# A change to a kernel

A Trainium2 kernel in raw Bass. Each change is traced through the code before it is run; then its result is given, and at the end why.

## The inputs

From the reference program:

~~~python
kernel_name = 'mk_seq_postln_d1_jaxref_r8_4de9b0'
~~~

The reference program's inputs, by name, type and shape:

~~~text
L0_attn_x: float32 [8, 512, 128]
L0_attn_w_qkv: float32 [3072, 128]
L0_attn_w_out: float32 [128, 1024]
L0_attn_b_out: float32 [128]
L0_attn_ln_g: float32 [64]
L0_attn_ln_b: float32 [64]
L0_attn_w1: float32 [16, 64]
L0_attn_b1: float32 [16]
L0_attn_w2: float32 [1, 16]
L0_attn_b2: float32 [1]
L0_ffn_g1: float32 [128]
L0_ffn_Wq: float32 [128, 128]
L0_ffn_Wdkv: float32 [128, 64]
L0_ffn_Wuk: float32 [64, 128]
L0_ffn_Wuv: float32 [64, 128]
L0_ffn_Wo: float32 [128, 128]
L0_ffn_g2: float32 [128]
L0_ffn_gate_w: float32 [128, 8]
L0_ffn_w1: float32 [8, 128, 256]
L0_ffn_w2: float32 [8, 256, 128]
~~~

## The kernel

This version passes the check below. Parts that the changes do not touch are left out, as marked.

~~~python
from contextlib import ExitStack
import numpy as np
import concourse.bass as bass
from concourse import mybir
ALU = mybir.AluOpType
ACT = mybir.ActivationFunctionType
AX = mybir.AxisListType.X
F32 = mybir.dt.float32
F32R = mybir.dt.float32r
BF16 = mybir.dt.bfloat16
NEG_MAX = float(np.finfo(np.float32).min)
ds = bass.ds
B, T, D = 8, 512, 128
P = 128
C = T // P
NC = B * C
H, DH = 16, 64
INNER = H * DH
NI = INNER // P
TOPK = 32
HB = P // TOPK
NH = B // HB
GH = 16
GR0 = 32
LN_EPS = 1e-5
RMS_EPS = 1e-6
MH, MD = 16, 8
LAT = 64
NG = MH // 4
R = 32
SHIFT = 3 * MD
NE, EH = 8, 256
BIG = -1e30
class Chain:
    def __init__(self, eng, sem):
        self.eng, self.sem, self.n, self.base = eng, sem, 0, 0
    def __call__(self, ins):
        self.n += 1
        ins.then_inc(self.sem, 1)
        self.eng.wait_ge(self.sem, self.base + self.n)
def head_at(k):
    return 2 * (k % (H // 2)) + k // (H // 2)
def gated_attention(nc, keep, x, xT, wqkvT, woutT, b_out, ln_g, ln_b, w1gT, b1g, w2gT, b2g):
    X, ident, SR, delta = keep["X"], keep["ident"], keep["SR"], keep["delta"]
    ctx = ExitStack()
    with ctx:
        def sb(name, shape, dt=F32):
            return ctx.enter_context(nc.sbuf_tensor(name, shape, dt))
        def sem(name):
            return ctx.enter_context(nc.semaphore(name))
        idle_q, idle_k = (keep[n][:, :, :, :, :].bitcast(F32).rearrange("p a c h r -> p (a c h r)") for n in ("qs", "ks"))
        XT = sb("XT", [P, B * T])
        WQKV = sb("WQKV", [P, 3 * INNER])
        WOUT, V1 = keep["WOUT"], keep["V1"]
        room = sb("room", [P, 8, T])
# ... lines 56 to 75 left out
        scores, gv, ones512, mask, pos, slot = (idle_q[0:B, T * i:T * i + T] for i in range(6))
# ... lines 77 to 80 left out
        GR = idle_k[:, 0:NC * (2 * TOPK + 1)].rearrange("p (i k) -> p i k", i=NC)
        Xg = sb("Xg", [P, B * TOPK])
        Xc = sb("Xc", [P, B * TOPK])
        xm = sb("xm", [P, B])
        QK = [XT[:, 0:2 * NI * P].rearrange("p (i t) -> p i t", t=P), keep["QK1"]]
        V = [sb("V0", [P, INNER]), V1]
        S0 = room[:, 0, :].rearrange("p (h t) -> p h t", t=TOPK)
        OT = room[:, 2:4, :].rearrange("p k (q t) -> p (k q) t", t=P)
        BDT = room[:, 4:8, :].rearrange("p k (q t) -> p (k q) t", t=P)
        mx = sb("mx", [P, 5, H])
        vmT = sb("vmT", [P, NI, B])
        base = sb("base", [B, D])
        base_all = sb("base_all", [P, B, D])
        bank = [ctx.enter_context(nc.psum_tensor(f"a{i}", [P, 512], F32)) for i in range(8)]
        ld_gate, ld_zero, ld_x, ld_w = sem("ld_gate"), sem("ld_zero"), sem("ld_x"), sem("ld_w")
        ld_xT = [sem(f"ld_xT{j}") for j in range(4)]
        ld_wq = sem("ld_wq")
        zeroed, consts = sem("zeroed"), sem("consts")
        wc_ready, cb_ps = sem("wc_ready"), sem("cb_ps")
        f_ps, f_sb, g_ps, g_used, std_ready, hpre, gelu, sc_ps = (
            sem(n) for n in ("f_ps", "f_sb", "g_ps", "g_used", "std_ready", "hpre", "gelu", "sc_ps"))
        sc_sb, sig, slot_ready, slotT_ps, slotT_sb, sr_ps, sr_sb, gr_ready = (
            sem(n) for n in ("sc_sb", "sig", "slot_ready", "slotT_ps", "slotT_sb", "sr_ps", "sr_sb", "gr_ready"))
        qk1_sb, bdT_zero = sem("qk1_sb"), sem("bdT_zero")
        xs_ps, xs_sb, qk_ps, q_sb, k_sb, v_ps, v_sb, vm_ps, vm_sb, base_ps, base_sb = (
            sem(n) for n in ("xs_ps", "xs_sb", "qk_ps", "q_sb", "k_sb", "v_ps", "v_sb", "vm_ps", "vm_sb", "base_ps", "base_sb"))
        s_ps, m_ready, s_shift, s_exp, em, bdT_ready, o_ps, o_sb, dl_ps, all_sb = (
            sem(n) for n in ("s_ps", "m_ready", "s_shift", "s_exp", "em", "bdT_ready", "o_ps", "o_sb", "dl_ps", "all_sb"))
        ld_next = sem("ld_next")
        wqk_ps, w1_scaled, w1_high = sem("wqk_ps"), sem("w1_scaled"), sem("w1_high")
        dve_own, pool_own, act_own = sem("dve_own"), sem("pool_own"), sem("act_own")
        block = ctx.enter_context(nc.Block())
        @block.sync
        def _(sp):
            sp.dma_start(WQKV[:, 0:INNER], wqkvT[:, 0:INNER]).then_inc(ld_wq, 16)
            sp.dma_start(gcol[0:DH, :], ln_g).then_inc(ld_gate, 16)
            sp.dma_start(gcol[DH:P, :], ln_g).then_inc(ld_gate, 16)
            sp.dma_start(bcol[0:DH, :], ln_b).then_inc(ld_gate, 16)
            sp.dma_start(bcol[DH:P, :], ln_b).then_inc(ld_gate, 16)
            sp.dma_start(b2col[:, :], b2g).then_inc(ld_gate, 16)
            sp.wait_ge(zeroed, 1)
            for k in range(2):
                sp.dma_start(w1raw[DH * k:DH * k + DH, GR0 * k:GR0 * k + GH], w1gT).then_inc(ld_zero, 16)
                for r in range(2):
                    rows = slice(64 * r + GR0 * k, 64 * r + GR0 * k + GH)
# ... lines 126 to 137 left out
        def _(pool):
# ... lines 139 to 155 left out
                               pattern=[[-1, P]], channel_multiplier=1))
            own(pool.affine_select(out=selb[:, :, :], in_=selb[:, :, :], compare_op=ALU.not_equal, fill=1.0, base=0,
                               pattern=[[-1, B], [0, P]], channel_multiplier=1))
            own(pool.affine_select(out=selh[:, :, :], in_=selh[:, :, :], compare_op=ALU.is_ge, fill=0.0, base=0,
                                   pattern=[[1, NH * P]], channel_multiplier=-TOPK))
            own(pool.affine_select(out=selh[:, :, :], in_=selh[:, :, :], compare_op=ALU.is_ge, fill=0.0,
                               base=TOPK - 1, pattern=[[-1, NH * P]], channel_multiplier=TOPK))
            own(pool.iota(iota32[:, :], pattern=[[1, TOPK]], base=0, channel_multiplier=0,
                      allow_small_or_imprecise_dtypes=True))
            for a in range(HB):
                own(pool.iota(rcol[TOPK * a:TOPK * (a + 1), :], pattern=[[0, 1]], base=0, channel_multiplier=1,
                          allow_small_or_imprecise_dtypes=True))
            pool.affine_select(out=keep["tri"][:, :, :], in_=keep["tri"][:, :, :], compare_op=ALU.is_gt, fill=0.0,
                               base=0, pattern=[[1, NE], [-1, NE]], channel_multiplier=0).then_inc(consts, 1)
            pool.wait_ge(consts, 1)
            own(pool.memset(keep["identb"][:, :], 0.0))
            own(pool.memset(keep["maskb"][:, :], 0.0))
            own(pool.affine_select(out=keep["identb"][:, :], in_=keep["identb"][:, :], compare_op=ALU.not_equal,
                               fill=1.0, base=0, pattern=[[-1, P]], channel_multiplier=1))
            for at in (0, T - P):
                tri = keep["maskb"][:, at:at + P]
                own(pool.affine_select(out=tri, in_=tri, compare_op=ALU.is_ge, fill=BIG, base=0, pattern=[[-1, P]],
                                       channel_multiplier=1))
            pool.wait_ge(wc_ready, 2)
            own(pool.memset(keep["va"][:, :, :, :], 0.0))
            own(pool.memset(keep["va"][:, :, :, MD:MD + 1], 1.0))
            own(pool.memset(keep["BDT1"], 0.0))
            pool.wait_ge(gr_ready, 1)
            pool.memset(BDT, 0.0).then_inc(bdT_zero, 1)
            pool.wait_ge(bdT_zero, 1)
            pool.wait_ge(sr_sb, 1)
            own(pool.memset(keep["qs"][:, :, :, :, :].bitcast(F32), 0.0))
            pool.wait_ge(w1_high, 1)
            own(pool.tensor_tensor(keep["w1l"][:, :, :], keep["w1raw"], keep["w1h"][:, :, :].bitcast(F32),
                                   ALU.subtract))
            pool.wait_ge(xs_ps, NH)
            own(pool.memset(keep["ks"][:, :, :, :, :].bitcast(F32), 0.0))
            own(pool.memset(keep["ks"][:, :, :, :, SHIFT:SHIFT + 2].bitcast(F32), 1.0))
            pool.wait_ge(all_sb, 2)
            for b in range(B):
                ts = slice(C * b, C * b + C)
                own(pool.tensor_tensor(X[:, ts, :], X[:, ts, :],
                                       base_all[:, b, :].unsqueeze(1).broadcast_to([P, C, D]), ALU.add))
        @block.tensor
        def _(pe):
# ... lines 201 to 208 left out
            def features(j):
                pe.wait_ge(ld_xT[j], 16)
                if j >= 2:
                    pe.wait_ge(f_sb, 2 * (j - 1))
                for k in range(2):
                    b = 2 * j + k
                    last = mm(bank[j % 2][DH * k:DH * k + DH, :], Wc[:, :], XT[:, T * b:T * b + T],
                              start=True, stop=True)
                last.then_inc(f_ps, 1)
            features(0)
            for j in range(B // 2):
                if j + 1 < B // 2:
                    features(j + 1)
                pe.wait_ge(f_sb, 2 * j + 2)
                i, rows = j // 2, slice(64 * (j % 2), 64 * (j % 2) + 64)
                mm(bank[2 + i][rows, :], w1g[:, :], Fc[:, j % 2, :], start=True, stop=True)
                if j == 2:
                    pe.wait_ge(wc_ready, 2)
                mm(bank[6 + i][rows, :], ones64[:, :], sq[:, j % 2, :], start=True, stop=True).then_inc(g_ps, 1)
            for i in range(NH):
                pe.wait_ge(gelu, i + 1)
                last = mm(bank[0][0:B, :], w2sel[:, i, :], hid[:, i, :], start=(i == 0), stop=(i == NH - 1))
            last.then_inc(sc_ps, 1)
            pe.wait_ge(ld_next, 16 * len(keep["loads"]))
            mm(bank[5][:, 0:2 * D], keep["wd"][:, :], keep["wu"][:, :, :], start=True, stop=True).then_inc(wqk_ps, 1)
            pe.wait_ge(slot_ready, 1)
            pe.wait_ge(sig, 1)
            for c in range(C):
                nc.tensor.transpose(bank[1][:, B * c:B * c + B], slot[:, P * c:P * c + P], ident[0:B, 0:B])
                last = nc.tensor.transpose(bank[1][:, 64 + B * c:64 + B * c + B], gv[:, P * c:P * c + P],
                                           ident[0:B, 0:B])
            last.then_inc(slotT_ps, 1)
            for n in range(NH):
                last = mm(bank[2 + n][:, :], selh[:, n, :], slot[:, :], start=True, stop=True)
            last.then_inc(sr_ps, 1)
            pe.wait_ge(ld_x, 16)
            pe.wait_ge(gr_ready, 1)
            pe.wait_ge(w1_scaled, 1)
            for b in range(B):
                o = (2 * TOPK + 1) * (b % HB)
                for c in range(C):
                    last = mm(bank[4 + b // HB][:, o:o + 2 * TOPK + 1], X[:, C * b + c, :], GR[:, C * b + c, :],
                              start=(c == 0), stop=(c == C - 1))
                if b % HB == HB - 1:
                    last.then_inc(xs_ps, 1)
            def queries_keys(n, banks):
                for g in range(4):
                    for k in range(4):
                        at = P * (4 * g + k)
                        last = mm(banks[g][:, P * k:P * k + P], WQKV[:, at:at + P], Xg[:, P * n:P * n + P],
                                  start=True, stop=True)
                    last.then_inc(qk_ps, 1)
            def values(n, banks):
                for k in range(2):
                    mm(banks[k][:, :], Xc[:, P * n:P * n + P],
                       WQKV[:, 2 * INNER + 512 * k:2 * INNER + 512 * k + 512], start=True, stop=True).then_inc(v_ps, 1)
            pe.wait_ge(xs_sb, 1)
            pe.wait_ge(ld_w, 48)
# ... lines 267 to 285 left out
            for i in range(NI):
                mm(bank[5][0:B, 0:D], vmT[:, i, :], WOUT[:, i, :], start=(i == 0), stop=False)
            mm(bank[5][0:B, 0:D], ones8[:, :], bout[:, :], start=False, stop=True).then_inc(base_ps, 1)
            pe.wait_ge(v_sb, 2)
            queries_keys(1, [bank[k] for k in (2, 3, 6, 7)])
# ... lines 291 to 294 left out
            last.then_inc(base_ps, 1)
            pe.wait_ge(qk1_sb, 2)
            values(1, bank[2:4])
            pe.wait_ge(bdT_ready, 1)
# ... lines 299 to 306 left out
            pe.wait_ge(o_sb, 2)
            pe.wait_ge(qk1_sb, 4)
            for i in range(NI):
                last = mm(bank[6][:, 0:D], OT[:, i, :], WOUT[:, i, :], start=(i == 0), stop=(i == NI - 1))
            last.then_inc(dl_ps, 1)
        @block.scalar
        def _(act):
            A = nc.scalar.activation
# ... lines 315 to 327 left out
            act.wait_ge(sc_sb, 1)
            A(gv[:, :], scores[:, :], ACT.Sigmoid).then_inc(sig, 1)
            wqkv, wgate, wexp2, w1raw = keep["wqkv"], keep["wgate"], keep["wexp2"], keep["w1raw"]
            g1c, g2c = keep["g1c"], keep["g2c"]
# ... lines 332 to 347 left out
            def other_half(g, of):
                act.wait_ge(qk_ps, 4 + g + 1)
                A(QK[1][:, 4 * g:4 * g + 4, :], of[:, :].rearrange("p (k t) -> p k t", k=4), ACT.Copy,
                  scale=DH ** -0.5 if g < 2 else 1.0).then_inc(qk1_sb, 1)
            act.wait_ge(m_ready, 1)
            A(mx[:, 1, :], mx[:, 0, :], ACT.Exp, scale=-1.0).then_inc(em, 1)
# ... lines 354 to 371 left out
        def _(dve):
            V_ = nc.vector
# ... lines 374 to 409 left out
            own(V_.tensor_tensor(pos[:, :], pos[:, :], mask[:, :], ALU.mult))
            V_.tensor_scalar(slot[:, :], pos[:, :], -1.0, None, ALU.add).then_inc(slot_ready, 1)
            dve.wait_ge(slotT_ps, 1)
            V_.tensor_copy(slotT[:, :, :], bank[1][:, 0:B * C].rearrange("p (c b) -> p b c", b=B))
# ... lines 414 to 455 left out
            dve.wait_ge(base_ps, 1)
            V_.tensor_copy(base[:, :], bank[5][0:B, 0:D]).then_inc(base_sb, 1)
            dve.wait_ge(em, 1)
            dve.wait_ge(s_exp, 1)
            own(V_.tensor_reduce(total, S0, AX, ALU.add))
            V_.tensor_tensor(S0, S0, e_.unsqueeze(2).broadcast_to([P, H, TOPK]), ALU.subtract)
            own(V_.scalar_tensor_tensor(out=total, in0=e_, scalar=float(T - TOPK), in1=total, op0=ALU.mult,
                                        op1=ALU.add))
            own(V_.reciprocal(r, total))
            own(V_.tensor_tensor(S0, S0, r.unsqueeze(2).broadcast_to([P, H, TOPK]), ALU.mult))
            dve.wait_ge(bdT_zero, 1)
            for a in range(HB):
                rows = slice(TOPK * a, TOPK * a + TOPK)
                last = V_.transpose(BDT[rows, :, rows], S0[rows, :, :])
            last.then_inc(bdT_ready, 1)
            dve.wait_ge(dl_ps, 1)
            V_.tensor_copy(delta[:, 0, :], bank[6][:, 0:D])
SCORES = [(cs, p) for cs in ((0, 1), (2,), (3,)) for p in (0, 1)]
WEIGHTS = [(kcs, p) for kcs in ((0,), (1,), (2, 3)) for p in (1, 0)]
SCORE_STEPS, WEIGHT_STEPS = len(SCORES), len(WEIGHTS)
SLOTS = NG * WEIGHT_STEPS
AHEAD = 12
HALF = T // 2
SELECT_AT = (2, 4, 6, 6)
VALUE_AT = (3, 5, 6, 7)
ADD_LAG = 2
UNIT_FROM = 12
IN_TURN = ("apply", "half scores", "half outputs", "half delta", "turn", "attnT", "project", "tokensT", "logits", "again", "keys", "queries", "nextT", "qkv", "hidden",
           "down")
BANKS = 3
AT = {
    0: [(0, "shift", 1)],
    1: [(0, "again", 1)],
    2: [(-1, "turn", 0)],
    3: [(-1, "turn", 1), (0, "values", 3)],
    4: [(-1, "turn", 2), (0, "keys", 3)],
    5: [(-1, "turn", 3), (0, "queries", 3)],
    6: [(-1, "attnT", 0), (0, "shift", 2)],
    7: [(-1, "project", 0), (-1, "statistics", 0), (0, "again", 2)],
    8: [(-1, "moments", 0), (-1, "root", 0)],
    9: [(1, "values", 0), (-1, "scale", 0), (-1, "residuals", 0), (1, "keys", 0)],
    10: [(-1, "tokensT", 0), (-1, "split", 0), (1, "queries", 0)],
    11: [(-1, "logits", 0), (-1, "rank", 0)],
    12: [(0, "shift", 3), (-1, "compare", 0)],
    13: [(0, "again", 3), (-1, "count", 0), (-1, "combine", 0), (2, "next", 0)],
    14: [(-2, "norm", 0), (-2, "norm root", 0)],
    15: [(1, "values", 1), (2, "nextT", 0), (-2, "result", 0)],
    16: [(1, "keys", 1)],
    17: [(1, "queries", 1)],
    18: [(1, "shift", 0), (2, "qkv", 0), (2, "parts", 0)],
    19: [(1, "again", 0), (2, "qkv", 1), (2, "parts", 1)],
    20: [(2, "qkv", 2), (2, "parts", 2)],
    21: [(1, "values", 2), (2, "qkv", 3), (2, "parts", 3)],
    22: [(1, "keys", 2)],
    23: [(1, "queries", 2)],
}
START = {}
LATER = {2: (0, 1), 3: (0, 12), 4: (1, 1), 5: (2, 1), 6: (3, 1), 7: (4, 1)}
OTHER_HALF = {(0, 4): [("half scores", 0)], (0, 5): [("half scores", 1)], (0, 6): [("half exponentials", 0)],
              (0, 7): [("half sums", 0)], (0, 8): [("half weights", 0)], (0, 9): [("half turned", 0)],
              (0, 10): [("half turned", 1)], (0, 16): [("half outputs", 0)], (0, 17): [("half outputs", 1)],
              (0, 18): [("half delta", 0)]}
def layer_norm(b, apply, deviations, variances, offset):
    for at, steps in ((apply, ["apply"]), (deviations, ["deviations"]), (variances, ["variances", "first root"]),
                      (offset, ["offset", "normalize"])):
        START.setdefault(at, []).extend((what, b, 0) for what in steps)
layer_norm(0, (-2, 8), (-2, 8), (-2, 8), (-2, 10))
layer_norm(1, (-2, 9), (-2, 9), (-2, 9), (-1, 11))
for b in range(2, B):
    trip, slot = LATER[b]
    layer_norm(b, *((trip, slot + i) for i in range(4)))
for at, steps in OTHER_HALF.items():
    START.setdefault(at, []).extend((what, 0, n) for what, n in steps)
def expert_units():
    units = []
    for e in range(NE):
        upto = 2 * NE if e == NE - 2 else min(2 * NE, 2 * e + 3)
        units += [("hidden", k) for k in range(sum(u[0] == "hidden" for u in units), upto)] + [("down", e)]
    slots = range(UNIT_FROM, UNIT_FROM + SLOTS)
    placed = []
    for slot, (what, n) in zip(slots, units):
        placed.append((slot, what, n))
        if what == "hidden":
            placed.append((slot + 1, "gate", n))
# ... lines 540 to 543 left out
def order_of_trip(b):
    units = expert_units()
    steps = []
    def put(what, of, n):
        if 0 <= of < B:
            steps.append((what, of, n))
    def experts(slot, kinds):
        for at, what, n in units:
            if what in kinds and at % SLOTS == slot:
                put(what, b - 1 - at // SLOTS, n)
    def value(slot):
        for kc, at in enumerate(VALUE_AT):
            g, i = divmod(slot - at, WEIGHT_STEPS)
            if i == 0:
                of, n = divmod(NG * C * b + C * g + kc, NG * C)
                put("value", of, n)
                if kc == C - 1:
                    put("heads", of, n // C)
    def select(slot):
        for kc, at in enumerate(SELECT_AT):
            g, i = divmod(slot - at, WEIGHT_STEPS)
            if i == 0:
                of, n = divmod(NG * C * b + C * g + kc, NG * C)
                put("select", of, n)
    for slot in range(SLOTS):
        n = slot + AHEAD
        select(slot)
        together = len(SCORES[n % SCORE_STEPS][0]) == 2
        if together:
            put("mask", b + n // SLOTS, n % SLOTS)
        put("weight", b, slot)
        put("score", b + n // SLOTS, n % SLOTS)
        if not together:
            put("mask", b + n // SLOTS, n % SLOTS)
        experts(slot, ("gate", "sum", "add"))
        put("maximum", b + n // SLOTS, n % SLOTS)
        value(slot)
        for after, what, k in AT.get(slot, []):
            put(what, b + after, k)
        steps += START.get((b, slot), [])
        experts(slot, ("hidden", "down"))
    return steps
def causal_attention_and_experts(nc, keep, out):
    X, ident, identb, maskb = keep["X"], keep["ident"], keep["identb"], keep["maskb"]
    qs, ks, mhalf, tri, SR, delta = (keep[n] for n in ("qs", "ks", "mhalf", "tri", "SR", "delta"))
    wqkv, wo, va, late = (keep[n] for n in ("wqkv", "wo", "va", "late"))
    WOUT, QK1, V1, S1, BDT1, OT1 = (keep[n] for n in ("WOUT", "QK1", "V1", "S1", "BDT1", "OT1"))
    w1h, w1l, wexp2, wgate = (keep[n] for n in ("w1h", "w1l", "wexp2", "wgate"))
    ctx = ExitStack()
    with ctx:
        def sb(name, shape, dt=F32):
            return ctx.enter_context(nc.sbuf_tensor(name, shape, dt))
        def sem(name):
            return ctx.enter_context(nc.semaphore(name))
        st1, mv1 = sb("st1", [P, C, 6]), sb("mv1", [P, 2, C, 2])
        ve1, rs1 = sb("ve1", [P, 2, 2, C]), sb("rs1", [P, 2, 2, C])
        rv1, off1 = sb("rv1", [P, 2, C]), sb("off1", [P, 2, C])
        xr = sb("xr", [P, C, D])
        xrT = sb("xrT", [P, T])
        qT = sb("qT", [P, 2, T], F32R)
        qT2 = sb("qT2", [P, 2, T], F32R)
        kT = sb("kT", [P, NG, T], F32R)
# ... lines 606 to 610 left out
        attnT = sb("attnT", [P, T])
# ... lines 612 to 624 left out
        before, equal = sb("before", [P, C, NE, NE]), sb("equal", [P, C, NE, NE])
# ... lines 626 to 630 left out
        psS = ctx.enter_context(nc.psum_tensor("psS", [P, 2, 512], F32))
        psW = ctx.enter_context(nc.psum_tensor("psW", [P, 2, 512], F32))
        psV = ctx.enter_context(nc.psum_tensor("psV", [P, 512], F32))
        turns = [ctx.enter_context(nc.psum_tensor(f"turn{k}", [P, 512], F32)) for k in range(BANKS)]
# ... lines 635 to 644 left out
        def bank(*step):
            return turns[bank_of[step][0]]
        def is_full(*step):
            return full[bank_of[step][0]]
        def is_free(*step):
            return free[bank_of[step][0]]
        def wait_full(eng, *step):
            eng.wait_ge(is_full(*step), bank_of[step][1] + 1)
        def wait_free(eng, *step):
            eng.wait_ge(is_free(*step), bank_of[step][1] + 1)
        def wait(eng, name, count):
            if count > 0:
                eng.wait_ge(s[name], count)
        out_v = out.rearrange("b (c p) d -> p (b c) d", p=P)
        block = ctx.enter_context(nc.Block())
        @block.sync
        def _(sp):
            for b in range(B):
                sp.wait_ge(s["out_ready"], b + 1)
                sp.dma_start(out_v[:, C * b:C * b + C, :], outb[:, :, :]).then_inc(s["out_done"], 16)
            sp.wait_ge(s["out_done"], 16 * B)
        @block.gpsimd
        def _(pool):
            own = Chain(pool, s["own_pool"])
            for what, b, n in order:
# ... lines 670 to 674 left out
                elif what == "next":
                    pool.wait_ge(s["x_ready"], b + 1)
                    pool.wait_ge(s["rs1_ready"], b + 1)
                    if b:
                        wait_full(pool, "nextT", b - 1, 0)
                    pool.tensor_tensor(xr[:, :, :], X[:, C * b:C * b + C, :],
                                       rs1[:, b % 2, 1, :].unsqueeze(2).broadcast_to([P, C, D]),
                                       ALU.mult).then_inc(s["xr_ready"], 1)
                elif what == "values":
                    wait_free(pool, "qkv", b, C - 1)
                    wait(pool, "pv_done", C * (NG * (b - 1) + n + 1))
                    pool.tensor_copy(va[:, :, 4 * n:4 * n + 4, 0:MD],
# ... lines 687 to 692 left out
                elif what == "scale":
                    pool.wait_ge(s["r2_ready"], b + 1)
                    if b:
                        wait_full(pool, "tokensT", b - 1, 0)
                    pool.tensor_tensor(t[:, :, :], x2[:, :, :], r2[:, :].unsqueeze(2).broadcast_to([P, C, D]),
                                       ALU.mult).then_inc(s["t_ready"], 1)
                elif what == "residuals":
                    wait_free(pool, "project", b, 0)
                    wait(pool, "out_ready", b - 1)
                    pool.tensor_tensor(acc[:, b % 2, :, :], X[:, C * b:C * b + C, :], x2[:, :, :],
                                       ALU.add).then_inc(s["both_ready"], 1)
                elif what == "select":
# ... lines 705 to 707 left out
                    pool.affine_select(out=blk, in_=blk, compare_op=ALU.is_ge, fill=0.0, base=0,
                                       pattern=[[0, 4], [1, P]], channel_multiplier=-1).then_inc(s["masked"], 1)
                elif what == "add":
                    if n == 0:
# ... lines 712 to 717 left out
                elif what == "norm root":
                    pool.wait_ge(s["ve3_ready"], b + 1)
                    pool.tensor_tensor(rs3[:, :], ve3[:, :], mhalf[:, 0:C], ALU.pow).then_inc(s["rs3_ready"], 1)
        @block.tensor
        def _(pe):
            mm, tr = nc.tensor.matmul, nc.tensor.transpose
            for step in order:
                what, b, n = step
                if what in IN_TURN:
                    into = bank(*step)
                    if bank_of[step][1]:
                        pe.wait_ge(is_free(*step), bank_of[step][1])
                if what == "apply":
                    i, a = divmod(b, HB)
                    rows = slice(TOPK * a, TOPK * a + TOPK)
                    if i:
                        wait_free(pe, "half delta", 0, 0)
                    for c in range(C):
                        last = mm(into[:, D * c:D * c + D], SR[rows, i, P * c:P * c + P], delta[rows, i, :],
                                  start=True, stop=True, tile_position=(TOPK * a, 0))
                    last.then_inc(is_full(*step), 1)
                elif what == "half scores":
                    rows = slice(DH * n, DH * n + DH)
                    for i in range(NI):
                        for a in range(HB):
                            at = slice(TOPK * a, TOPK * a + TOPK)
                            last = mm(into[at, TOPK * i:TOPK * i + TOPK], QK1[rows, i, at], QK1[rows, NI + i, at],
                                      start=True, stop=True, tile_position=(DH * n, TOPK * a))
                    last.then_inc(is_full(*step), 1)
                elif what == "half outputs":
                    pe.wait_ge(s["half_T"], 2)
                    for k in range(H):
                        h = head_at(k)
                        i, rows = h // 2 - 4 * n, slice(DH * (h % 2), DH * (h % 2) + DH)
                        if 0 <= i < 4:
                            last = mm(into[rows, P * i:P * i + P], V1[:, DH * h:DH * h + DH], BDT1[:, k, :],
                                      start=True, stop=True)
                    last.then_inc(is_full(*step), 1)
                elif what == "half delta":
                    for i in range(2):
                        wait_free(pe, "half outputs", 0, i)
                    for i in range(NI):
                        last = mm(into[:, 0:D], OT1[:, i, :], WOUT[:, i, :], start=(i == 0), stop=(i == NI - 1))
                    last.then_inc(is_full(*step), 1)
                elif what == "nextT":
                    pe.wait_ge(s["xr_ready"], b + 1)
                    for c in range(C):
                        last = tr(into[:, P * c:P * c + P], xr[:, c, :], ident[:, :])
                    last.then_inc(is_full(*step), 1)
                elif what == "qkv":
                    if n == 0:
                        wait_free(pe, "nextT", b, 0)
                    mm(into[:, 0:3 * D], xrT[:, P * n:P * n + P], wqkv[:, :], start=True,
                       stop=True).then_inc(is_full(*step), 1)
                elif what in ("keys", "queries", "again"):
                    stack = ks if what == "keys" else qs
                    if what == "again":
                        pe.wait_ge(s["shift_ready"], NG * b + n + 1)
                    elif n == 0:
                        for c in range(C):
                            wait_free(pe, "qkv", b, c)
                    for c in range(C):
                        last = tr(into[:, P * c:P * c + P],
                                  stack[:, b % 2, c, 4 * n:4 * n + 4, :].rearrange("p h r -> p (h r)").bitcast(F32),
                                  ident[:, :])
                    last.then_inc(is_full(*step), 1)
                elif what == "turn":
                    if n == 0:
                        pe.wait_ge(s["oT_sb"], NG * b + NG)
                    for g in range(NG):
                        last = tr(into[:, P * g:P * g + P], oT[:, g, P * n:P * n + P], ident[:, :])
                    last.then_inc(is_full(*step), 1)
                elif what == "attnT":
                    for c in range(C):
                        wait_free(pe, "turn", b, c)
                    for c in range(C):
                        last = tr(into[:, P * c:P * c + P], attn[:, c, :], ident[:, :])
                    last.then_inc(is_full(*step), 1)
                elif what == "project":
                    wait_free(pe, "attnT", b, 0)
                    for c in range(C):
                        last = mm(into[:, D * c:D * c + D], attnT[:, P * c:P * c + P], wo[:, :], start=True,
                                  stop=True)
                    last.then_inc(is_full(*step), 1)
                elif what == "tokensT":
                    pe.wait_ge(s["t_ready"], b + 1)
                    for c in range(C):
                        last = tr(into[:, P * c:P * c + P], t[:, c, :], ident[:, :])
                    last.then_inc(is_full(*step), 1)
                elif what == "logits":
                    wait_free(pe, "tokensT", b, 0)
                    for c in range(C):
                        last = mm(into[:, NE * c:NE * c + NE], tT[:, P * c:P * c + P], wgate[:, :], start=True,
                                  stop=True)
                    last.then_inc(is_full(*step), 1)
                elif what == "hidden":
                    e, k = divmod(n, 2)
                    if n == 0:
                        pe.wait_ge(s["tT_split"], b + 1)
                    for i, (w, v) in enumerate(((w1h, tTh), (w1h, tTl), (w1l, tTh))):
                        last = mm(into[:, :], w[:, e, P * k:P * k + P], v[:, :], start=(i == 0), stop=(i == 2))
                    last.then_inc(is_full(*step), 1)
                elif what == "down":
                    for k in range(2):
                        wait_free(pe, "hidden", b, 2 * n + k)
                    for c in range(C):
                        for k in range(2):
                            last = mm(into[:, D * c:D * c + D], hid[:, n % 2, k, P * c:P * c + P],
                                      wexp2[:, n, k, :], start=(k == 0), stop=(k == 1))
                    last.then_inc(is_full(*step), 1)
                elif what == "score":
                    g, i = divmod(n, SCORE_STEPS)
                    u = NG * b + g
                    cs, p = SCORES[i]
                    if i == 0:
                        wait_free(pe, "queries", b, g)
                        wait_free(pe, "keys", b, g)
                    if len(cs) == 1:
                        wait(pe, "max_ready", SCORE_STEPS * u + i)
# ... lines 837 to 858 left out
                elif what == "weight":
# ... lines 860 to 862 left out
                    if i == 0:
                        wait_free(pe, "again", b, g)
                    wait(pe, "exp_ready", WEIGHT_STEPS * u + i)
                    for i, kc in enumerate(kcs):
# ... lines 867 to 886 left out
        def _(act):
            A = nc.scalar.activation
            for what, b, n in order:
# ... lines 890 to 899 left out
                elif what == "half exponentials":
                    for i in range(2):
                        wait_free(act, "half scores", 0, i)
                    A(mh[:, 1, :], mh[:, 0, :], ACT.Exp, scale=-1.0).then_inc(s["half_em"], 1)
                    A(S1, S1, ACT.Exp).then_inc(s["half_exp"], 1)
                elif what == "half outputs":
                    wait_full(act, "half outputs", 0, n)
                    A(OT1[:, 4 * n:4 * n + 4, :], bank("half outputs", 0, n)[:, :].rearrange("p (k t) -> p k t", k=4),
                      ACT.Copy).then_inc(is_free("half outputs", 0, n), 1)
                elif what == "nextT":
                    A(xrT[:, :], src[:, :], ACT.Copy).then_inc(is_free(what, b, n), 1)
                elif what == "parts":
                    wait_full(act, "qkv", b, n)
                    src = bank("qkv", b, n)
                    q, k = (src[:, D * i:D * i + D].rearrange("p (h m) -> p h m", m=MD).unsqueeze(
# ... lines 915 to 920 left out
                elif what == "attnT":
                    A(attnT[:, :], src[:, :], ACT.Copy).then_inc(is_free(what, b, n), 1)
                elif what == "keys":
                    wait(act, "st_ps", WEIGHT_STEPS * (u - 3))
                    A(kT[:, n, :], src[:, :], ACT.Copy).then_inc(is_free(what, b, n), 1)
                elif what == "queries":
                    wait(act, "s_ps", SCORE_STEPS * (u - 1))
                    A(qT[:, u % 2, :], src[:, :], ACT.Copy).then_inc(is_free(what, b, n), 1)
                elif what == "again":
                    wait(act, "st_ps", WEIGHT_STEPS * (u - 1))
                    A(qT2[:, u % 2, :], src[:, :], ACT.Copy).then_inc(is_free(what, b, n), 1)
                elif what == "tokensT":
                    if b:
                        wait_full(act, "hidden", b - 1, 2 * NE - 1)
                    A(tTh[:, :], src[:, :], ACT.Copy)
                    A(tT[:, :], src[:, :], ACT.Copy).then_inc(is_free(what, b, n), 1)
                elif what == "combine":
                    act.wait_ge(s["lg_shift"], b + 1)
                    A(ex[:, :, :], lgx[:, :, :], ACT.Exp).then_inc(s["lg_exp"], 1)
                elif what == "hidden":
                    if b or n >= 2:
                        before = 2 * NE * b + n - 2
                        wait_free(act, "hidden", before // (2 * NE), before % (2 * NE))
                    wait_full(act, "hidden", b, n)
                    A(tanh[:, n % 2, :], bank("hidden", b, n)[:, :], ACT.Tanh, scale=0.5).then_inc(s["tanh_ready"], 1)
                elif what == "moments":
                    wait_free(act, "project", b, 0)
                    wait(act, "r2_ready", b)
                    for c in range(C):
# ... lines 950 to 958 left out
                elif what == "heads":
                    act.wait_ge(s["pv_done"], C * (u + 1))
                    if n == 0 and b:
                        wait_full(act, "turn", b - 1, C - 1)
                    A(oT[:, n, :], psV[:, :], ACT.Copy).then_inc(s["oT_sb"], 1)
                elif what == "weight":
# ... lines 965 to 971 left out
                    else:
                        into = prob[:, kcs[0], 2 * p:2 * p + 2, P * kcs[0]:T]
                        src = psW[:, :, 0:T - P * kcs[0]]
                    A(into, src, ACT.Exp).then_inc(s["exp_ready"], 1)
        @block.vector
        def _(dve):
            V = nc.vector
            own = Chain(dve, s["own_dve"])
            for what, b, n in order:
                if what == "parts":
# ... lines 982 to 986 left out
                    V.tensor_tensor(ks[:, b % 2, n, :, MD:2 * MD], k, ks[:, b % 2, n, :, 0:MD].bitcast(F32),
                                    ALU.subtract).then_inc(is_free("qkv", b, n), 1)
                elif what == "apply":
                    xb = X[:, C * b:C * b + C, :]
                    wait_full(dve, "apply", b, 0)
                    V.tensor_tensor(xb, xb, bank("apply", b, 0)[:, :].rearrange("p (c d) -> p c d", d=D),
                                    ALU.add).then_inc(is_free("apply", b, 0), 1)
                elif what == "deviations":
                    wait_free(dve, "apply", b, 0)
                    for c in range(C):
                        last = V.bn_stats(st1[:, c, :], X[:, C * b + c, :])
# ... lines 998 to 1013 left out
                elif what == "half scores":
                    heads = slice(NI * n, NI * n + NI)
                    src = bank("half scores", 0, n)[:, 0:NI * TOPK].rearrange("p (k t) -> p k t", t=TOPK)
                    wait_full(dve, "half scores", 0, n)
                    own(V.tensor_reduce(mh[:, 0, heads], src, AX, ALU.max))
                    own(V.tensor_scalar(mh[:, 0, heads], mh[:, 0, heads], 0.0, None, ALU.max))
                    V.tensor_tensor(S1[:, heads, :], src, mh[:, 0, heads].unsqueeze(2).broadcast_to([P, NI, TOPK]),
                                    ALU.subtract).then_inc(is_free("half scores", 0, n), 1)
                elif what == "half sums":
                    dve.wait_ge(s["half_em"], 1)
# ... lines 1024 to 1036 left out
                elif what == "half delta":
                    wait_full(dve, "half delta", 0, 0)
                    V.tensor_copy(delta[:, 1, :], bank("half delta", 0, 0)[:, 0:D]).then_inc(is_free("half delta", 0, 0), 1)
                elif what == "maximum":
                    g, i = divmod(n, SCORE_STEPS)
# ... lines 1042 to 1055 left out
                elif what == "turn":
                    wait_full(dve, "turn", b, n)
                    src = bank("turn", b, n)[:, :].rearrange("p (h r) -> p h r", r=R)
                    own(V.reciprocal(rden[:, n, :], src[:, :, MD]))
                    V.tensor_tensor(attn[:, n, :].rearrange("p (h m) -> p h m", m=MD), src[:, :, 0:MD],
                                    rden[:, n, :].unsqueeze(2).broadcast_to([P, MH, MD]),
                                    ALU.mult).then_inc(is_free("turn", b, n), 1)
                elif what == "statistics":
                    wait_full(dve, "project", b, 0)
                    wait(dve, "both_ready", b)
                    V.tensor_tensor(x2[:, :, :], X[:, C * b:C * b + C, :],
                                    bank("project", b, 0)[:, :].rearrange("p (c d) -> p c d", d=D),
                                    ALU.add).then_inc(is_free("project", b, 0), 1)
                elif what == "split":
                    wait_free(dve, "tokensT", b, 0)
# ... lines 1071 to 1074 left out
                    V.tensor_copy(lg[:, :, :], bank("logits", b, 0)[:, 0:C * NE].rearrange("p (c e) -> p c e", e=NE)
                                  ).then_inc(is_free("logits", b, 0), 1)
# ... lines 1077 to 1130 left out
INPUTS = ["x", "xT", "wqkvT", "woutT", "b_out", "ln_g", "ln_b", "w1gT", "b1g", "w2gT", "b2g"]
def program(nc, ins, out):
    with ExitStack() as ctx:
        def sb(name, shape, dt=F32):
            return ctx.enter_context(nc.sbuf_tensor(name, shape, dt))
        keep = {
            "X": sb("X", [P, NC, D]),
            "qs": sb("qs", [P, 2, C, MH, R], F32R),
            "ks": sb("ks", [P, 2, C, MH, R], F32R),
            "ident": sb("ident", [P, P]),
            "identb": sb("identb", [P, P], BF16),
            "maskb": sb("maskb", [P, T], BF16),
            "tri": sb("tri", [P, NE, NE]),
            "SR": sb("SR", [P, NH, T]),
            "delta": sb("delta", [P, NH, D]),
# ... lines 1146 to 1154 left out
        keep.update(wqkv=sb("wqkv", [P, 3 * D]), wo=sb("wo", [P, D]), wd=sb("wd", [LAT, D]),
                    wu=sb("wu", [LAT, 2, D]), g1c=sb("g1c", [P, 1]))
# ... lines 1157 to 1172 left out
def kernel(**inputs):
# ... lines 1174 to 1202 left out
    for name, v in laid.items():
        arrays[f"in_{name}"] = v = np.ascontiguousarray(v)
        ins[name] = nc.dram_tensor(f"in_{name}", v.shape, mybir.dt.from_np(v.dtype), kind="ExternalInput").ap()
    out = nc.dram_tensor("out", tokens.shape, F32, kind="ExternalOutput").ap()
# ... lines 1207 to 1210 left out
~~~

## The check

Each version is built for the chip and then run in the instruction-level simulator with its race detector on. The run must end, and the outputs must be finite and agree with the reference within bounds. A version can fail by a data race, a semaphore race, a deadlock, NaN or inf, wrong values, a read of memory that it has not written, or a refusal by the build. The simulator fills memory that was never written with NaN and refuses most reads of bytes that still belong to an earlier tile.

## Change 1, to the kernel above

~~~diff
--- before.py
+++ after.py
@@ -31,6 +31,7 @@
 SHIFT = 3 * MD
 NE, EH = 8, 256
 BIG = -1e30
+ROUNDS_FROM = 5
 class Chain:
     def __init__(self, eng, sem):
         self.eng, self.sem, self.n, self.base = eng, sem, 0, 0
@@ -231,6 +232,14 @@
             last.then_inc(sc_ps, 1)
             pe.wait_ge(ld_next, 16 * len(keep["loads"]))
             mm(bank[5][:, 0:2 * D], keep["wd"][:, :], keep["wu"][:, :, :], start=True, stop=True).then_inc(wqk_ps, 1)
+            def unread(count):
+                for i in range(count):
+                    mm(bank[6][:, :], keep["identb"][:, :], keep["maskb"][:, :], start=True, stop=True)
+            for i in range(TOPK // 8):
+                pe.wait_ge(dve_own, ROUNDS_FROM + 2 * i)
+                unread(4)
+            pe.wait_ge(dve_own, ROUNDS_FROM + TOPK // 4)
+            unread(6)
             pe.wait_ge(slot_ready, 1)
             pe.wait_ge(sig, 1)
             for c in range(C):
@@ -241,6 +250,7 @@
             for n in range(NH):
                 last = mm(bank[2 + n][:, :], selh[:, n, :], slot[:, :], start=True, stop=True)
             last.then_inc(sr_ps, 1)
+            unread(10)
             pe.wait_ge(ld_x, 16)
             pe.wait_ge(gr_ready, 1)
             pe.wait_ge(w1_scaled, 1)
@@ -480,7 +490,7 @@
 VALUE_AT = (3, 5, 6, 7)
 ADD_LAG = 2
 UNIT_FROM = 12
-IN_TURN = ("apply", "half scores", "half outputs", "half delta", "turn", "attnT", "project", "tokensT", "logits", "again", "keys", "queries", "nextT", "qkv", "hidden",
+IN_TURN = ("apply", "unread", "half scores", "half outputs", "half delta", "turn", "attnT", "project", "tokensT", "logits", "again", "keys", "queries", "nextT", "qkv", "hidden",
            "down")
 BANKS = 3
 AT = {
@@ -515,6 +525,8 @@
               (0, 7): [("half sums", 0)], (0, 8): [("half weights", 0)], (0, 9): [("half turned", 0)],
               (0, 10): [("half turned", 1)], (0, 16): [("half outputs", 0)], (0, 17): [("half outputs", 1)],
               (0, 18): [("half delta", 0)]}
+UNREAD_AT = ([(-1, slot) for slot in range(SLOTS - AHEAD, SLOTS)] + [(0, slot) for slot in range(SLOTS)] +
+             [(1, slot) for slot in range(UNIT_FROM)])
 def layer_norm(b, apply, deviations, variances, offset):
     for at, steps in ((apply, ["apply"]), (deviations, ["deviations"]), (variances, ["variances", "first root"]),
                       (offset, ["offset", "normalize"])):
@@ -581,6 +593,8 @@
         for after, what, k in AT.get(slot, []):
             put(what, b + after, k)
         steps += START.get((b, slot), [])
+        if (b, slot) in UNREAD_AT:
+            steps.append(("unread", b, slot))
         experts(slot, ("hidden", "down"))
     return steps
 def causal_attention_and_experts(nc, keep, out):
@@ -736,6 +750,9 @@
                         last = mm(into[:, D * c:D * c + D], SR[rows, i, P * c:P * c + P], delta[rows, i, :],
                                   start=True, stop=True, tile_position=(TOPK * a, 0))
                     last.then_inc(is_full(*step), 1)
+                elif what == "unread":
+                    mm(into[:, :], identb[:, :], maskb[:, :], start=True, stop=True).then_inc(is_full(*step), 1)
+                    mm(into[:, :], identb[:, :], maskb[:, :], start=True, stop=True).then_inc(is_free(*step), 1)
                 elif what == "half scores":
                     rows = slice(DH * n, DH * n + DH)
                     for i in range(NI):
~~~

### Trace

1. Hunks in the diff's order.
 - `ROUNDS_FROM = 5` is a new constant.
 - In the first phase's tensor block, `unread(count)` issues matmuls into `bank[6]` from `identb` [128,128] bf16 and `maskb` [128,512] bf16. It is called 4 x 4 times behind `dve_own` waits, 6 times behind one more such wait, and 10 times after `sr_ps`.
 - `IN_TURN` gains "unread".
 - `UNREAD_AT` lists slots 12..23 of trip -1, 0..23 of trip 0 and 0..11 of trip 1.
 - `order_of_trip` appends `("unread", b, slot)` before the hidden/down units.
 - The second tensor block gains a branch of two matmuls into the turn bank. The first increments `full`, the second `free`.

2. Operand legality. Both operands are bf16 in SBUF and the output is fp32 in PSUM. The output has 512 columns, 2048 bytes, exactly one bank. K is 128 and M is 128. Each matmul has `start=True, stop=True`, so nothing accumulates. `maskb` holds 0 and -1e30, so the products stay finite once it is written. No SBUF is added.

3. The `dve_own` waits. The loop runs i = 0..3 with thresholds 5, 7, 9, 11, and the last wait is 5 + 8 = 13. Does the count reach 13 before DVE blocks on `slotT_ps`? The top-k rounds lie in lines 374 to 409, left out. The names fit four rounds of two `own` calls, and the printed `own(V_.tensor_tensor(pos...` adds one more before `slot_ready`. No printed line shows a shortfall. One engine alone performs these increments, each followed by its own wait, so a threshold has one identifiable increment.

4. `bank[6]` before the first `unread`. With j = 0,1 (i = 0), `mm(bank[6 + i][rows, :], ones64..., sq...)` fills it. Is its reader finished? PE has already passed `pe.wait_ge(gelu, i + 1)` for both i, and `gelu` comes downstream of the normalisation that needs those sums. The reading line itself is among those left out. The later printed writes, `queries_keys(1, [... 6, 7])` and the delta product, are PE's. The Trainium skill's PSUM page says PE matmuls start and complete in program order and their writes land in issue order, so overwriting the unread result is safe.

5. Who writes `identb` and `maskb`, and when? The pool block, after `consts`:
 `own(pool.memset(keep["identb"][:, :], 0.0))`
 `own(pool.memset(keep["maskb"][:, :], 0.0))`
 then `affine_select` on `identb`, and two more on `maskb` at columns 0 and 384. All of these increment only the pool's own chain semaphore. The preceding public signal, `.then_inc(consts, 1)` on `tri`, is raised before the first of these writes, so a wait on `consts` does not cover them.

6. Which signal could carry those writes to PE before the first `unread(4)`? The next pool signals in print are:
 - `bdT_zero`, which follows `pool.wait_ge(gr_ready, 1)`.
 - the second phase's start.

 `gr_ready` belongs to the gather matrix GR, built from `slotT`. That needs `slotT_ps`, which PE raises after the unread calls. So `bdT_zero` is too late. `pool.wait_ge(wc_ready, 2)` makes the pool wait for others and publishes nothing.

7. Could the PE waits imply it transitively? PE has waited on `gelu`, `ld_next`, `f_sb` and `wc_ready`, and now `dve_own`. Those concern features, hidden units, weight loads and DVE top-k rounds on `scores`. None needs the bf16 identity or mask. A cross-engine wait on `pool_own` in an omitted line would close it, but none is printed, and the previous version read these tensors only in the second phase, behind the block's end. The five writes may finish early in time, but that is not an order. Engines run independently and synchronise only by semaphores, as the Trainium skill's architecture page states. So on the printed lines PE's read of `identb` and `maskb` races with the pool's writes.

8. Second phase, order. At ("unread", -1, 12) the operands lie behind the first block's end. The head of the loop waits `is_free` up to the bank's earlier use count. For use k, the first matmul brings `full` to k+1 and the second brings `free` to k+1. The next user of the bank waits `free >= k+1`, which PE itself supplies on completion. For the first use (k = 0) there is no wait and no earlier reader. A later consumer increments `free` only after its own `full`, so increments on one bank are sequential.

9. Does the denser rotation over three banks deadlock? Take slot 13: `again 3`, `unread`, then a unit. `again` is freed by ACT's copy at the same order position, and a hidden unit of slot 12 is freed by its gate at the head of slot 13. In trip 0, slot 4, a half-scores step, a keys step and the unread rotate the three banks, and the first two are consumed at their own positions. Last: ("unread", 1, 11) comes after `logits` and `rank` in its slot. The placement of "sum" for `down` is omitted. ACT's `queries` wait at slot 10 needs scores of the third group, finished by slot 5. No cycle shows.

10. Does any other engine mishandle the new step? Printed branches test for specific names, so "unread" falls through. The preamble at lines 890 to 899 is left out. Keys `(what, b, slot)` are unique, so the bank table does not collide.

11. Weighing. The second-phase additions close on their `free`/`full` pairing, and the `dve_own` thresholds look consistent. The remaining fault is the first-phase read of `identb` and `maskb`, written by the pool with no printed signal to PE before `gr_ready`. It comes first in the run, at the first `unread(4)`. Values stay unaffected because the result is never read, so the race detector's report of an unordered SBUF access is the expected failure. Only an omitted wait on the pool's chain would save it.

Verdict before the run: it fails with a data race (chance of passing: 33 in 100).

### Result

The version failed with a data race.

~~~text
RaceCondition: Single-core race (core 0)
READ(maskb) without proper synchronization with prior op WRITE(maskb) which is Pool instruction #31, but this READ is only synchronized with Pool instructions through #29.
Prior Instruction I-144 :  PL Memset wait:S[pool_own]>=23 out=[dt.bfloat16@maskb_set:[[512, 128], [1, 512]]] mode=Const constant=0  update:S[pool_own]++1
Current Instruction I-238 :  PE Matmult wait:S[dve_own]>=5 out=[dt.float32@a6_set:[[512, 128], [1, 512]]] in=[dt.bfloat16@maskb_set:[[512, 128], [1, 512]], dt.bfloat16@identb_set:[[128, 128], [1, 128]]] start_tensor_calc=True stop_tensor_calc=True tile_size=(128, 128) tile_position=(0, 0) 
~~~

## Trying a fix

Steps 5 to 7 found it: Matmult I-238, behind only `dve_own>=5`, reads `maskb` ordered through Pool #29, while Memset I-144 is #31. The repair gives the pool's bf16 constants a completion signal that PE awaits before the first `unread`; `identb` needs it equally.

~~~diff
--- before.py
+++ after.py
@@ -97,5 +97,5 @@
         ld_xT = [sem(f"ld_xT{j}") for j in range(4)]
         ld_wq = sem("ld_wq")
-        zeroed, consts = sem("zeroed"), sem("consts")
+        zeroed, consts, bf_consts = sem("zeroed"), sem("consts"), sem("bf_consts")
         wc_ready, cb_ps = sem("wc_ready"), sem("cb_ps")
         f_ps, f_sb, g_ps, g_used, std_ready, hpre, gelu, sc_ps = (
@@ -172,10 +172,11 @@
             own(pool.memset(keep["identb"][:, :], 0.0))
             own(pool.memset(keep["maskb"][:, :], 0.0))
-            own(pool.affine_select(out=keep["identb"][:, :], in_=keep["identb"][:, :], compare_op=ALU.not_equal,
-                               fill=1.0, base=0, pattern=[[-1, P]], channel_multiplier=1))
             for at in (0, T - P):
                 tri = keep["maskb"][:, at:at + P]
                 own(pool.affine_select(out=tri, in_=tri, compare_op=ALU.is_ge, fill=BIG, base=0, pattern=[[-1, P]],
                                        channel_multiplier=1))
+            pool.affine_select(out=keep["identb"][:, :], in_=keep["identb"][:, :], compare_op=ALU.not_equal,
+                               fill=1.0, base=0, pattern=[[-1, P]], channel_multiplier=1).then_inc(bf_consts, 1)
+            pool.wait_ge(bf_consts, 1)
             pool.wait_ge(wc_ready, 2)
             own(pool.memset(keep["va"][:, :, :, :], 0.0))
@@ -236,4 +237,5 @@
                 for i in range(count):
                     mm(bank[6][:, :], keep["identb"][:, :], keep["maskb"][:, :], start=True, stop=True)
+            pe.wait_ge(bf_consts, 1)
             for i in range(TOPK // 8):
                 pe.wait_ge(dve_own, ROUNDS_FROM + 2 * i)
~~~

The `identb` select now comes last, after four writes that the pool has each awaited, so `bf_consts` covers all five. The pool raises it before its waits on `wc_ready` and `gr_ready`, so no cycle is visible. One semaphore is added, and the pool's chain counts one fewer, which matters only if an omitted line names a count. A fault in `bank[6]` or in the second phase's `full` and `free` pairing could still show; a pass is likely. Chance of passing: 82 in 100.

The patched version passed the check.

The run confirms, in the simulator only (the patched version was not run on a chip), that the signal cures the race and that no other fault shows. PE now waits for Pool's bf16 constants, order it needs; every `unread` product stays. The reordering of the selects was not tested alone. In the cause, "behind only `dve_own>=5`" is too narrow: PE had also passed waits such as those on `gelu` and `ld_next`; the message shows that none of them ordered it after the `maskb` memset.

## Why change 1 failed

The rule is from the Trainium skill's architecture page: engines run in parallel and synchronise only through semaphores. A chain on `pool_own` orders Pool's own instructions, and PE needs a wait, direct or through another engine, on a signal ordered after the last write. Before the change, no printed PE line of the first phase reads these constants. The second phase, which takes them up as `identb` and `maskb`, lies behind the first block's end, which protects its reads.

On a chip the read is equally unordered, but the products land in `bank[6]`; no printed line reads them before a later `start=True` product replaces them. The output would likely be unharmed (not run).

The trace in hindsight. The forecast was right, and by the right cause. Steps 5 to 7 decided it, and their finding holds for the first `unread(4)`. Step 6's "after the unread calls" is too wide: `unread(10)` comes after both `slotT_ps` and `sr_ps`. Step 9's example at slot 13 is false. The printed units start at slot 12, and `put(what, b - 1 - at // SLOTS, n)` drops those of a negative trip, so on the printed lines no hidden or down unit stands in any slot of `UNREAD_AT`.

The thresholds 5, 7, 9, 11 and 13 recount correctly, as does 2048 bytes for 512 fp32. Step 5's "two more on `maskb` at columns 0 and 384" matches `(0, T - P)`.

Steps 3, 4, 9 and 10 rested partly on left-out lines. The patched version keeps those `dve_own` waits, the use of `bank[6]` and the second-phase steps, so within the simulator the doubts there are settled. The doubt about a hidden wait on `pool_own` is settled by the message, which finds none that covers #31. Step 7's statement that the previous version read these tensors only in the second phase rests on left-out lines.

To carry over. When a change adds or moves a read of constants to an earlier phase on another engine, list every write of those bytes and find a signal ordered after all of them that the reader waits on, directly or through another engine; a writer's own chain does not order another engine that never waits on it.
